# A change to a kernel

A Trainium2 kernel in Tile for eight cores. Each change is traced through the code before it is run; then its result is given, and at the end why.

## The inputs

From the reference program:

~~~python
kernel_name = 'mk_decoder_preln_d1_seqx_r8_06e241'
~~~

The reference program's inputs, by name, type and shape, before any split over the cores:

~~~text
x: bfloat16 [32, 64, 256]
ctx_1024: bfloat16 [32, 64, 128]
L0_attn_Wq: bfloat16 [256, 2048]
L0_attn_Wk: bfloat16 [256, 2048]
L0_attn_Wv: bfloat16 [256, 2048]
L0_attn_Ww: bfloat16 [256, 2048]
L0_attn_cq: bfloat16 [2048, 4]
L0_attn_ck: bfloat16 [2048, 4]
L0_attn_cv: bfloat16 [2048, 4]
L0_attn_Wf1: bfloat16 [256, 128]
L0_attn_Wf2: bfloat16 [128, 2048]
L0_attn_Wb: bfloat16 [256, 16]
L0_attn_Wg1: bfloat16 [256, 128]
L0_attn_Wg2: bfloat16 [128, 2048]
L0_attn_bg2: bfloat16 [2048]
L0_attn_norm_w: bfloat16 [128]
L0_attn_Wo: bfloat16 [2048, 256]
L0_xattn_Wq: bfloat16 [256, 2048]
L0_xattn_Wk: bfloat16 [128, 2048]
L0_xattn_Wv: bfloat16 [128, 2048]
L0_xattn_Wo: bfloat16 [2048, 256]
L0_xattn_gq: bfloat16 [128]
L0_xattn_gk: bfloat16 [128]
L0_ffn_gate_w: bfloat16 [8, 256]
L0_ffn_expert_w: bfloat16 [8, 256, 256]
L0_ffn_expert_b: bfloat16 [8, 256]
~~~

## The kernel

This version passes the check below. Lines that stand in the diff are not repeated here, as marked.

~~~python
from contextlib import ExitStack
import ml_dtypes
import numpy as np
from concourse import mybir
import concourse.bass as bass
from concourse.kernels.custom_comms.mesh import tile_mesh_allgather_device
BF = mybir.dt.bfloat16
F16 = mybir.dt.float16
F32 = mybir.dt.float32
F32R = mybir.dt.float32r
U16 = mybir.dt.uint16
ACT = mybir.ActivationFunctionType
ALU = mybir.AluOpType
AX = mybir.AxisListType
CAP = 1.0e30
SCALE = 128 ** -0.5
def input_shard_spec():
    c = ("core_a", "core_b", "hbm")
    return {"x": (c, None, None), "ctx_1024": (c, None, None)}
def _consts():
    idx = np.arange(128)
    b, s = idx // 64, idx % 64
    ch = s // 32
    same = (b[:, None] == b[None, :]) & (ch[:, None] == ch[None, :])
    ident = np.eye(128)
    m1 = np.where(same, np.where(idx[:, None] <= idx[None, :], 0.5, -0.5), 0.0)
    rb, rh, rs = idx // 64, (idx % 64) // 32, idx % 32
    base = np.where(
        b[:, None] == rb[None, :],
        np.where(s[:, None] >= 32, -0.5, np.where(s[:, None] > rs[None, :], -1.0, 0.0)),
        0.0,
    )
    sel = (b[:, None] == rb[None, :]) & (s[:, None] == rs[None, :])
    mask1 = (same & (idx[:, None] <= idx[None, :])) * 1.0
    ch_, cb_ = idx // 64, (idx % 64) // 32
    mask2 = ((rh[:, None] == ch_[None, :]) & (rb[:, None] == cb_[None, :])) * 1.0
    a = (rh[None, :] == 0) * 1.0
    cat = np.concatenate(
        [ident, m1, base * a, base * (1 - a), sel * a, sel * (1 - a), np.ones((128, 128))], axis=1
    ).astype(ml_dtypes.bfloat16)
    f = np.concatenate([np.eye(128), mask1 * (SCALE / 4), mask2 * (SCALE / 4), np.full((128, 32), -0.5)], axis=1).astype(np.float32)
    pm = np.concatenate([np.tile(mask1, (1, 4)), np.tile(mask2, (1, 2))], axis=1).astype(np.uint16)
    return cat, pm, f
def kernel(tc, ins, outs):
    nc = tc.nc
    V, S, G, T = nc.vector, nc.scalar, nc.gpsimd, nc.tensor
    out = outs[0]
    cat, pm, fc = _consts()
    cat_d = nc.inline_tensor(cat, name="kc_cat")
    pm_d = nc.inline_tensor(pm, name="kc_pm")
    fc_d = nc.inline_tensor(fc, name="kc_f")
# ... lines 52 to 62 stand in the diff
            return wp.tile(shape, dt, name=name, tag=tag or name)
        last_ln = [None]
        def act(o, i, f, **kw):
            ins_ = S.activation(o, i, f, **kw)
            if f in (ACT.Exp, ACT.Tanh):
                tc.add_manual_dep(ins_.ins, last_ln[0].ins.name,
                                  mybir.DependencyInfo(mybir.DependencyClass.NoSync, mybir.DependencyReason.DATA), reason="table order")
            return ins_
        S.preload_act_table_set("natural_log_exp_and_others")
        xs = P([128, 2, 256], BF, "xs")
        nc.sync.dma_start(out=xs[:], in_=ins["x"][:, :, :].rearrange("b s d -> (b s) d").rearrange("(a p) d -> p a d", p=128))
        cst = P([128, 896], BF, "cst")
        nc.scalar.dma_start(out=cst[:], in_=cat_d[:, :])
        ident, m1, m2a, m2b, sela, selb, ones = [cst[:, i * 128:(i + 1) * 128] for i in range(7)]
        def ld2(key, n, name):
            t = P([128, 2, n], BF, name)
            nc.sync.dma_start(out=t[:], in_=ins[key][:, :].rearrange("(a p) n -> p a n", p=128))
            return t
        wf1 = ld2("L0_attn_Wf1", 128, "wf1")
        wf2 = [W([128, 512], BF, "wf2") for _ in range(4)]
        for c in range(2):
            nc.sync.dma_start(out=wf2[c][:], in_=ins["L0_attn_Wf2"][:, c * 512:(c + 1) * 512])
        cr = P([16, 3, 512], BF, "cr")
        for i, k in enumerate(("cv", "ck", "cq")):
            nc.scalar.dma_start(out=cr[:, i, :], in_=ins["L0_attn_" + k][:, :].rearrange("(h p) i -> h (p i)", p=128))
        br = P([16, 128], BF, "br")
        nc.scalar.dma_start(out=br[:], in_=ins["L0_attn_bg2"][:].rearrange("(h p) -> h p", p=128))
        wq = [{k: W([128, 2, 512], BF, "W" + k) for k in "wkqv"} for _ in range(4)]
        def loadW(r):
            for k in "wkqv":
                nc.sync.dma_start(out=wq[r][k][:], in_=ins["L0_attn_W" + k][:, r * 512:(r + 1) * 512].rearrange("(a p) n -> p a n", p=128))
        loadW(0)
        for c in range(2, 4):
            nc.sync.dma_start(out=wf2[c][:], in_=ins["L0_attn_Wf2"][:, c * 512:(c + 1) * 512])
        wg1 = ld2("L0_attn_Wg1", 128, "wg1")
        wb = ld2("L0_attn_Wb", 16, "wb")
        wg2 = [W([128, 512], BF, "wg2") for _ in range(4)]
        nc.sync.dma_start(out=wg2[0][:], in_=ins["L0_attn_Wg2"][:, 0:512])
        fcs = P([128, 416], F32, "fcs")
        nc.sync.dma_start(out=fcs[:], in_=fc_d[:, :])
        eyef, mk1, mk2, mhalf = fcs[:, 0:128], fcs[:, 128:256], fcs[:, 256:384], fcs[:, 384:416]
        pmk = P([128, 768], U16, "pmk")
        nc.sync.dma_start(out=pmk[:], in_=pm_d[:, :])
        vr = P([3, 128], BF, "vr")
        for i, k in enumerate(("L0_attn_norm_w", "L0_xattn_gq", "L0_xattn_gk")):
            nc.sync.dma_start(out=vr[i:i + 1, :], in_=ins[k][:].rearrange("(a p) -> a p", a=1))
        for r in range(1, 4):
            loadW(r)
            nc.sync.dma_start(out=wg2[r][:], in_=ins["L0_attn_Wg2"][:, r * 512:(r + 1) * 512])
        wo = P([128, 16, 256], BF, "wo")
        nc.sync.dma_start(out=wo[:], in_=ins["L0_attn_Wo"][:, :].rearrange("(h p) n -> p h n", p=128))
        cx = P([128, 2, 128], BF, "cx")
        nc.sync.dma_start(out=cx[:], in_=ins["ctx_1024"][:, :, :].rearrange("b s d -> (b s) d").rearrange("(a p) d -> p a d", p=128))
        xwkv = P([128, 2, 2048], BF, "xwkv")
        nc.sync.dma_start(out=xwkv[:, 0], in_=ins["L0_xattn_Wk"][:, :])
        nc.sync.dma_start(out=xwkv[:, 1], in_=ins["L0_xattn_Wv"][:, :])
        xwk, xwv = xwkv[:, 0], xwkv[:, 1]
        xwq = []
        for c, k in enumerate("wkqv"):
            t = W([128, 2, 512], BF, "xwq", "W" + k)
            nc.sync.dma_start(out=t[:], in_=ins["L0_xattn_Wq"][:, c * 512:(c + 1) * 512].rearrange("(a p) n -> p a n", p=128))
            xwq.append(t)
        xwo = P([128, 16, 256], BF, "xwo")
        nc.sync.dma_start(out=xwo[:], in_=ins["L0_xattn_Wo"][:, :].rearrange("(h p) n -> p h n", p=128))
        eb = P([8, 256], BF, "eb")
        nc.sync.dma_start(out=eb[:], in_=ins["L0_ffn_expert_b"][:, :])
        gw8 = P([8, 256], BF, "gw8")
        nc.sync.dma_start(out=gw8[:], in_=ins["L0_ffn_gate_w"][:, :])
        one = P([128, 1], F32, "one")
        V.memset(one[:], 1.0)
        def layernorm(src, dst, a, tag):
            s6 = W([128, 6], F32, "s6" + tag)
            mv = W([128, 2], F32, "mv" + tag)
            V.bn_stats(s6[:], src)
            V.bn_aggr(mv[:], s6[:])
            V.tensor_scalar(mv[:, 1:2], mv[:, 1:2], 1e-5, None, op0=ALU.add)
# ... lines 139 to 145 stand in the diff
        id16 = P([128, 128], F16, "id16")
        V.tensor_copy(id16[:], ident)
        hT = P([128, 2, 256], F16, "hT")
        for a in range(2):
            hn = W([128, 256], F16, "hn")
# ... lines 151 to 157 stand in the diff
            V.tensor_copy(d[:], p[:, 0:256])
            return d
        f1T = rank1(wf1, "f1T")
        l = P([128, 2, 2048], F16, "l")
# ... lines 162 to 168 stand in the diff
                V.tensor_scalar(u[:], u[:], 1.0e19, None, op0=ALU.min)
# ... lines 170 to 182 stand in the diff
        V.tensor_scalar(bgh[:], pv_[:, 0:16], 0.5, None, op0=ALU.mult)
        nrm = P([128, 4], F32, "nrm")
        V.tensor_copy(nrm[:, 0:3], pv_[:, 16:19])
# ... lines 186 to 192 stand in the diff
        beta = P([128, 2, 16], F32, "beta")
        bv = beta[:].rearrange("p a h -> p (a h)")
        act(bv, pb[:, 0:32], ACT.Tanh, scale=0.5)
        V.tensor_scalar(bv, bv, 0.5, 0.5, op0=ALU.mult, op1=ALU.add)
        pads = []
        for i in range(4):
            t = P([128, 2, 4, 68], F16, f"pad{i}")
            V.memset(t[:], 0.0)
            pads.append(t)
        npad = [0]
        c1 = P([128, 2, 16], F32, "c1")
        c1b = P([128, 2, 16], F16, "c1b")
        c2 = P([128, 2, 8], F32, "c2")
        rd = {}
        CW = {"w": "cv", "v": "cv", "q": "cq", "k": "ck"}
        def conv_round(r):
            qk = {k: W([128, 4, 256], F16, "c" + k) for k in "wkqv"}
# ... lines 210 to 274 stand in the diff
            r2 = P([128, 4, 128], F16, f"r2m{i}")
            r1 = P([128, 4, 128], F16, f"r1m{i}")
            V.memset(a2[:].bitcast(F32), 0.0)
            V.memset(r2[:], 0.0)
            V.memset(r1[:], 0.0)
            zp.append((a2, r2, r1))
        acc1 = ps2.tile([128, 2, 256], F32, name="acc1", tag="acc")
        nz = [0]
        def half2(ap):
# ... lines 284 to 295 stand in the diff
            G.tensor_tensor(mc1[:], mk1.unsqueeze(1).to_broadcast([128, 4, 128]), c1[:, a, hs].unsqueeze(2).to_broadcast([128, 4, 128]), op=ALU.mult)
            mc2 = W([128, 2, 128], F32, "mc2")
            c2b = c2[:, a, r * 2:r * 2 + 2].unsqueeze(2).to_broadcast([128, 2, 128])
            G.tensor_tensor(mc2[:], mk2.unsqueeze(1).to_broadcast([128, 2, 128]), c2b, op=ALU.mult)
            lh = l[:, a, sl].rearrange("p (g j m) -> p g j m", g=2, j=2)
            px = pt("px")
            T.matmul(px[:], m1, l[:, a, sl], start=True, stop=True)
# ... lines 303 to 308 stand in the diff
            pA = pt("pA")
            for h in range(4):
                T.matmul(pA[:, h * 128:(h + 1) * 128], qk["k"][:, h, tok], qk["q"][:, h, tok], start=True, stop=True)
            ex = W([128, 2, 512], F32, "ex")
            act(ex[:, 0, :], px[:], ACT.Exp)
# ... lines 314 to 319 stand in the diff
            for g in range(2):
                T.transpose(pw[:, 512 + g * 128:640 + g * 128], pair0("w", g), id16[:])
# ... lines 322 to 331 stand in the diff
                T.matmul(o, A1[:, h * 128:(h + 1) * 128], E[:, h * 128:(h + 1) * 128], start=True, stop=False)
# ... lines 333 to 350 stand in the diff
            for g in range(2):
                T.transpose(pv[:, 512 + g * 128:640 + g * 128], pair0("v", g), id16[:])
            v1 = W([128, 4, 128], F16, "v1")
# ... lines 354 to 359 stand in the diff
            for h in range(4):
# ... lines 361 to 366 stand in the diff
            pR2 = pt("pR2")
            for g in range(2):
                T.matmul(pR2[:, g * 128:(g + 1) * 128], ET[:, 512 + g * 128:640 + g * 128], half2(PT[:, 2 * g:2 * g + 2, :]), start=True, stop=True)
# ... lines 370 to 375 stand in the diff
                T.matmul(o, r1m[:, h, :], v1[:, h, :], start=True, stop=False)
# ... lines 377 to 382 stand in the diff
            G.tensor_scalar(ss[:, 4:8], ss[:, 4:8], 4e-5, None, op0=ALU.mult)
            V.scalar_tensor_tensor(ss[:, 0:4], ss[:, 0:4], 1.0 / 128, ss[:, 4:8], op0=ALU.mult, op1=ALU.add)
# ... lines 385 to 390 stand in the diff
            oT = W([128, 4, 128], F16, "oT")
            V.scalar_tensor_tensor(oT[:], pOT[:, 0:512].rearrange("p (h t) -> p h t", h=4), nw, gT[:, :, tok], op0=ALU.mult, op1=ALU.mult)
# ... lines 393 to 435 stand in the diff
        V.tensor_copy(gwT[:].rearrange("p k e -> p (k e)"), pgw[:, 0:16])
        x1 = P([128, 2, 256], F32, "x1")
        h2T = P([128, 2, 256], F16, "h2T", "hT")
        for a in range(2):
            V.tensor_tensor(x1[:, a, :], acc1[:, a, :], xs[:, a, :], op=ALU.add)
            hn2 = W([128, 256], F16, "hn2", "hn")
            layernorm(x1[:, a, :], hn2[:], a, "2")
            transpose_tok(hn2, h2T, a)
# ... lines 444 to 454 stand in the diff
                        T.matmul(p[:, j * 256:(j + 1) * 256], xwq[h // 4][:, k, (h % 4) * 128:(h % 4) * 128 + 128], h2T[:, k, :], start=(k == 0), stop=(k == 1))
# ... lines 456 to 511 stand in the diff
            V.tensor_copy(h3f[:, a].rearrange("p k t -> p (k t)"), p[:, 0:256])
            S.activation(h3T[:, a].rearrange("p k t -> p (k t)"), p[:, 0:256], ACT.Copy)
            pl = pt("pl")
            for k in range(2):
# ... lines 516 to 521 stand in the diff
            V.tensor_tensor(d2[:, 0:1], m8[:, 1:2], m8[:, 0:1], op=ALU.subtract)
            act(d2[:, 0:1], d2[:, 0:1], ACT.Exp)
            V.tensor_scalar(d2[:, 1:2], d2[:, 0:1], 1.0, None, op0=ALU.add)
            V.reciprocal(d2[:, 1:2], d2[:, 1:2])
# ... lines 526 to 531 stand in the diff
            pgt = pt("pgt")
# ... lines 533 to 544 stand in the diff
                for j in range(2):
                    e = e2 * 2 + j
# ... lines 547 to 552 stand in the diff
        ev = every[:].rearrange("p r (a d) -> p (r a) d", a=2)
        for i in range(2):
            nc.sync.dma_start(out=of[:, i * 8:(i + 1) * 8, :], in_=ev[:, i * 8:(i + 1) * 8, :])
~~~

## The check

Each version is built for the chip and then run in the instruction-level simulator with its race detector on. The run must end, and the outputs must be finite and agree with the reference within bounds. A version can fail by a data race, a semaphore race, a deadlock, NaN or inf, wrong values, a read of memory that it has not written, or a refusal by the build. The simulator fills memory that was never written with NaN and refuses most reads of bytes that still belong to an earlier tile. Tile gives a tile its slot at its first write; tiles of one tag take their slots in the order in which the code first writes them, while other ready work may be reordered; a deadlock over slots is found when the kernel is built.

## Change 1, to the kernel above

~~~diff
--- before.py
+++ after.py
@@ -52,11 +52,27 @@
     with ExitStack() as st:
         cp = st.enter_context(tc.tile_pool(name="const", bufs=1))
         wp = st.enter_context(tc.tile_pool(name="work", bufs=2))
-        ps = st.enter_context(tc.tile_pool(name="ps", bufs=7, space=bass.MemoryType.PSUM))
+        psA = st.enter_context(tc.tile_pool(name="psA", bufs=2, space=bass.MemoryType.PSUM))
+        psB = st.enter_context(tc.tile_pool(name="psB", bufs=2, space=bass.MemoryType.PSUM))
+        psC = st.enter_context(tc.tile_pool(name="psC", bufs=3, space=bass.MemoryType.PSUM))
         ps2 = st.enter_context(tc.tile_pool(name="ps2", bufs=1, space=bass.MemoryType.PSUM))
-        def pt(name, dt=F32):
-            n = 512 if dt in (F32, F32R) else 1024
-            return ps.tile([128, n], dt, tag="ps", name=name)
+        def mkpt(pool, tag):
+            def f(name, dt=F32):
+                n = 512 if dt in (F32, F32R) else 1024
+                return pool.tile([128, n], dt, tag=tag, name=name + tag)
+            return f
+        ptA, ptB, ptC = mkpt(psA, "A"), mkpt(psB, "B"), mkpt(psC, "C")
+        pts = (ptA, ptB)
+        def run(*gens):
+            gens = [list(g) if isinstance(g, tuple) else [g, 1] for g in gens]
+            while gens:
+                for g in list(gens):
+                    for _ in range(g[1]):
+                        try:
+                            next(g[0])
+                        except StopIteration:
+                            gens.remove(g)
+                            break
         def P(shape, dt, name, tag=None):
             return cp.tile(shape, dt, name=name, tag=tag or name)
         def W(shape, dt, name, tag=None):
@@ -139,7 +155,7 @@
             G.tensor_tensor(mv[:, 1:2], mv[:, 1:2], mhalf[:, 0:1], op=ALU.pow)
             V.tensor_scalar(dst, src, mv[:, 0:1], mv[:, 1:2], op0=ALU.subtract, op1=ALU.mult)
         def transpose_tok(hn, d, a):
-            p = pt("ptr", F16)
+            p = pts[a]("ptr", F16)
             for k in range(2):
                 T.transpose(p[:, k * 128:(k + 1) * 128], hn[:, k * 128:(k + 1) * 128], id16[:])
             V.tensor_copy(d[:, :, a * 128:(a + 1) * 128], p[:, 0:256].rearrange("p (k t) -> p k t", k=2))
@@ -151,7 +167,7 @@
             layernorm(xs[:, a, :], hn[:], a, "1")
             transpose_tok(hn, hT, a)
         def rank1(w, name):
-            p = pt("pr" + name)
+            p = ptC("pr" + name)
             for k in range(2):
                 T.matmul(p[:, 0:256], w[:, k, :], hT[:, k, :], start=(k == 0), stop=(k == 1))
             d = P([128, 256], F16, name)
@@ -162,7 +178,7 @@
         for c in range(4):
             for a in range(2):
                 sl = slice(c * 512, (c + 1) * 512)
-                p = pt("pz")
+                p = pts[a]("pz")
                 T.matmul(p[:], f1T[:, a * 128:(a + 1) * 128], wf2[c][:], start=True, stop=True)
                 u = W([128, 512], F32, "u", "sc")
                 S.activation(u[:], p[:], ACT.Exp, scale=-1.0)
@@ -170,13 +186,13 @@
                 last_ln[0] = S.activation(l[:, a, sl], u[:], ACT.Ln, bias=one[:])
         cw = {}
         for i, k in enumerate(("cv", "ck", "cq")):
-            p = pt("pcw", BF)
+            p = ptC("pcw", BF)
             v = cr[:, i, :].rearrange("h (p i) -> h i p", i=4)
             for j in range(4):
                 T.transpose(p[:, j * 16:(j + 1) * 16], v[:, j, :], ident[0:16, 0:16])
             cw[k] = P([128, 16, 4], BF, "cw" + k)
             V.tensor_copy(cw[k][:], p[:, 0:64].rearrange("p (i h) -> p h i", i=4))
-        pv_ = pt("pvec", BF)
+        pv_ = ptC("pvec", BF)
         T.transpose(pv_[:, 0:16], br[:], ident[0:16, 0:16])
         T.transpose(pv_[:, 16:19], vr[:], ident[0:3, 0:3])
         bgh = P([128, 16], F32, "bgh")
@@ -186,7 +202,7 @@
         V.tensor_scalar(nrm[:, 3:4], nrm[:, 1:2], nrm[:, 2:3], SCALE, op0=ALU.mult, op1=ALU.mult)
         nw, gqk = nrm[:, 0:1], nrm[:, 3:4]
         g1T = rank1(wg1, "g1T")
-        pb = pt("pb")
+        pb = ptC("pb")
         for a in range(2):
             for k in range(2):
                 T.matmul(pb[:, a * 16:(a + 1) * 16], hT[:, k, a * 128:(a + 1) * 128], wb[:, k, :], start=(k == 0), stop=(k == 1))
@@ -210,65 +226,87 @@
             gT = W([128, 4, 256], F16, "gT")
             sub = {k: W([128, 2, 4, 2, 32], F16, "sub" + k) for k in "wkv"}
             rd[r] = (qk, gT, sub)
-            pss = pt("pss")
-            for hp in range(2):
+            hs = slice(r * 4, r * 4 + 4)
+            rn = W([128, 2, 4], F32, "rn")
+            diags = {}
+            def mkdiag(hp, k):
                 h0 = r * 4 + hp * 2
-                diag = {}
-                for k in ("cv", "ck", "cq"):
-                    diag[k] = W([128, 8, 128], BF, "dg" + k)
-                    G.affine_select(
-                        diag[k][:], cw[k][:, h0:h0 + 2, :].rearrange("p h i -> p (h i)").unsqueeze(2).to_broadcast([128, 8, 128]),
-                        pattern=[[0, 8], [-1, 128]], compare_op=ALU.is_equal, fill=0.0, base=0, channel_multiplier=1)
-                for k in "wkqv":
-                    p = pt("pp")
+                d = diags[hp, k] = W([128, 8, 128], BF, "dg" + k)
+                G.affine_select(
+                    d[:], cw[k][:, h0:h0 + 2, :].rearrange("p h i -> p (h i)").unsqueeze(2).to_broadcast([128, 8, 128]),
+                    pattern=[[0, 8], [-1, 128]], compare_op=ALU.is_equal, fill=0.0, base=0, channel_multiplier=1)
+            def proj(hp, k):
+                p = ptC("pp")
+                for j in range(2):
+                    for kk in range(2):
+                        T.matmul(p[:, j * 256:(j + 1) * 256], wq[r][k][:, kk, (hp * 2 + j) * 128:(hp * 2 + j + 1) * 128], hT[:, kk, :],
+                                 start=(kk == 0), stop=(kk == 1))
+                pad = pads[npad[0] % 4]
+                npad[0] += 1
+                src = p[:].rearrange("p (j b t) -> p j b t", j=2, b=4)
+                if r == 0 or k == "q":
+                    V.tensor_copy(pad[:, :, :, 4:68], src)
+                else:
+                    S.activation(pad[:, :, :, 4:68], src, ACT.Copy)
+                return pad
+            def taps(hp, k, pad):
+                pc = ptC("pc")
+                for j in range(2):
+                    for i in range(4):
+                        T.matmul(pc[:, j * 256:(j + 1) * 256], diags[hp, CW[k]][:, j * 4 + i, :], pad[:, j, :, 1 + i:65 + i],
+                                 start=(i == 0), stop=(i == 3))
+                th = W([128, 512], F32, "th")
+                act(th[:], pc[:], ACT.Tanh, scale=0.5)
+                V.scalar_tensor_tensor(qk[k][:, hp * 2:hp * 2 + 2, :].rearrange("p h t -> p (h t)"), th[:], 1.0, pc[:],
+                                       op0=ALU.add, op1=ALU.mult)
+                if k in sub:
+                    G.tensor_copy(sub[k][:, hp], qk[k][:, hp * 2:hp * 2 + 2, :].rearrange("p j (b t) -> p b j t", b=4)[:, :, :, 0:32])
+            def ssq(hp):
+                w2 = W([128, 2, 256], BF, "w2")
+                V.tensor_tensor(w2[:], qk["w"][:, hp * 2:hp * 2 + 2, :], qk["w"][:, hp * 2:hp * 2 + 2, :], op=ALU.mult)
+                pss = ptC("pss")
+                for a in range(2):
                     for j in range(2):
-                        for kk in range(2):
-                            T.matmul(p[:, j * 256:(j + 1) * 256], wq[r][k][:, kk, (hp * 2 + j) * 128:(hp * 2 + j + 1) * 128], hT[:, kk, :],
-                                     start=(kk == 0), stop=(kk == 1))
-                    pad = pads[npad[0] % 4]
-                    npad[0] += 1
-                    src = p[:].rearrange("p (j b t) -> p j b t", j=2, b=4)
-                    if k in "wq":
-                        V.tensor_copy(pad[:, :, :, 4:68], src)
-                    else:
-                        S.activation(pad[:, :, :, 4:68], src, ACT.Copy)
-                    pc = pt("pc")
-                    for j in range(2):
-                        for i in range(4):
-                            T.matmul(pc[:, j * 256:(j + 1) * 256], diag[CW[k]][:, j * 4 + i, :], pad[:, j, :, 1 + i:65 + i],
-                                     start=(i == 0), stop=(i == 3))
-                    th = W([128, 512], F32, "th")
-                    act(th[:], pc[:], ACT.Tanh, scale=0.5)
-                    V.scalar_tensor_tensor(qk[k][:, hp * 2:hp * 2 + 2, :].rearrange("p h t -> p (h t)"), th[:], 1.0, pc[:],
-                                           op0=ALU.add, op1=ALU.mult)
-                    if k in sub:
-                        G.tensor_copy(sub[k][:, hp], qk[k][:, hp * 2:hp * 2 + 2, :].rearrange("p j (b t) -> p b j t", b=4)[:, :, :, 0:32])
-                    if k == "w":
-                        w2 = W([128, 2, 256], BF, "w2")
-                        G.tensor_tensor(w2[:], qk["w"][:, hp * 2:hp * 2 + 2, :], qk["w"][:, hp * 2:hp * 2 + 2, :], op=ALU.mult)
-                        for a in range(2):
-                            for j in range(2):
-                                c = a * 4 + hp * 2 + j
-                                T.matmul(pss[:, c:c + 1], w2[:, j, a * 128:(a + 1) * 128], ones[:, 0:1], start=True, stop=True)
-                p = pt("pg")
+                        c = a * 2 + j
+                        T.matmul(pss[:, c:c + 1], w2[:, j, a * 128:(a + 1) * 128], ones[:, 0:1], start=True, stop=True)
+                V.tensor_scalar(rn[:, :, hp * 2:hp * 2 + 2], pss[:, 0:4].rearrange("p (a j) -> p a j", a=2), 4e-6, None, op0=ALU.add)
+            def gate(hp):
+                p = ptC("pg")
                 for j in range(2):
                     T.matmul(p[:, j * 256:(j + 1) * 256], wg2[r][:, (hp * 2 + j) * 128:(hp * 2 + j + 1) * 128], g1T[:], start=True, stop=True)
                 for j in range(2):
-                    act(gT[:, hp * 2 + j, :], p[:, j * 256:(j + 1) * 256], ACT.Tanh, scale=0.5, bias=bgh[:, h0 + j:h0 + j + 1])
+                    h = r * 4 + hp * 2 + j
+                    act(gT[:, hp * 2 + j, :], p[:, j * 256:(j + 1) * 256], ACT.Tanh, scale=0.5, bias=bgh[:, h:h + 1])
                 gv = gT[:, hp * 2:hp * 2 + 2, :].rearrange("p h t -> p (h t)")
                 G.tensor_scalar(gv, gv, 0.5, 0.5, op0=ALU.mult, op1=ALU.add)
-            hs = slice(r * 4, r * 4 + 4)
-            rn = W([128, 2, 4], F32, "rn")
+            units = [(hp, k) for hp in range(2) for k in "wkqv"]
+            prev = None
+            for n, (hp, k) in enumerate(units):
+                if k == "w":
+                    for kk in ("cv", "ck", "cq"):
+                        mkdiag(hp, kk)
+                pad = proj(hp, k)
+                if prev is not None:
+                    taps(*prev)
+                    if prev[1] == "k":
+                        ssq(prev[0])
+                prev = (hp, k, pad)
+                yield
+            taps(*prev)
+            yield
             rv = rn[:].rearrange("p a h -> p (a h)")
-            V.tensor_scalar(rv, pss[:, 0:8], 4e-6, None, op0=ALU.add)
             G.tensor_tensor(rv, rv, mhalf[:, 0:8], op=ALU.pow)
             G.tensor_tensor(c1[:, :, hs], rn[:], beta[:, :, hs], op=ALU.mult)
             G.tensor_copy(c1b[:, :, hs], c1[:, :, hs])
-            pc2 = pt("pc2")
+            gate(0)
+            yield
+            pc2 = ptC("pc2")
             cpair = c1b[:, :, hs].rearrange("p a (g j) -> p a g j", j=2)
             T.matmul(pc2[:, 0:4], sela, cpair[:, :, :, 0], start=True, stop=False)
             T.matmul(pc2[:, 0:4], selb, cpair[:, :, :, 1], start=False, stop=True)
             V.tensor_copy(c2[:, :, r * 2:r * 2 + 2], pc2[:, 0:4].rearrange("p (a g) -> p a g", a=2))
+            gate(1)
+            yield
         zp = []
         for i in range(2):
             a2 = P([128, 4, 128], F32R, f"a2m{i}")
@@ -284,12 +322,12 @@
             return ap.rearrange("p g (b t) -> p g b t", b=2)[:, :, :, 32:64]
         def attn_group(r, a):
             qk, gT, sub = rd[r]
+            pt = pts[a]
             h0 = r * 4
             hs = slice(h0, h0 + 4)
             sl = slice(h0 * 128, (h0 + 4) * 128)
             tok = slice(a * 128, (a + 1) * 128)
-            a2m, r2m, r1m = zp[nz[0] % 2]
-            nz[0] += 1
+            a2m, r2m, r1m = zp[a]
             def pair0(k, g):
                 return sub[k][:, g, 2 * a:2 * a + 2].rearrange("p b j t -> p (b j t)")
             mc1 = W([128, 4, 128], F32, "mc1")
@@ -303,6 +341,7 @@
             px2 = pt("px2")
             T.matmul(px2[:, 0:256], m2a, lh[:, :, 0, :], start=True, stop=False)
             T.matmul(px2[:, 0:256], m2b, lh[:, :, 1, :], start=False, stop=True)
+            yield
             for g in range(2):
                 T.matmul(px2[:, 256 + g * 128:384 + g * 128], pair0("k", g), half2(qk["q"][:, 2 * g:2 * g + 2, tok]), start=True, stop=True,
                          skip_group_check=True)
@@ -314,6 +353,7 @@
             act(ex[:, 1, :], px[:], ACT.Exp, scale=-1.0)
             ex2 = W([128, 256], F32, "ex2")
             act(ex2[:], px2[:, 0:256], ACT.Exp)
+            yield
             pw = pt("pw", F16)
             for h in range(4):
                 T.transpose(pw[:, h * 128:(h + 1) * 128], qk["w"][:, h, tok], id16[:])
@@ -322,10 +362,12 @@
             E = W([128, 768], F32R, "E")
             V.scalar_tensor_tensor(E[:, 0:512], ex[:, 0, :], CAP, pw[:, 0:512], op0=ALU.min, op1=ALU.mult)
             V.tensor_tensor(E[:, 512:768], ex2[:], pw[:, 512:768], op=ALU.mult)
+            yield
             A1 = W([128, 512], F32R, "A1")
             V.tensor_tensor(A1[:], pA[:], mc1[:].rearrange("p h t -> p (h t)"), op=ALU.mult)
             V.tensor_tensor(half2(a2m[:]), px2[:, 256:512].rearrange("p (g b t) -> p g b t", g=4, b=2),
                             mc2[:].rearrange("p g (j b t) -> p (g j) b t", j=2, b=2), op=ALU.mult)
+            yield
             pS = pt("pS")
             for h in range(4):
                 o = pS[:, h * 128:(h + 1) * 128]
@@ -333,18 +375,21 @@
                 T.matmul(o, a2m[:, h, :], E[:, 512 + (h // 2) * 128:640 + (h // 2) * 128], start=False, stop=True)
             sc = W([128, 4, 128], F32, "sc")
             V.scalar_tensor_tensor(sc[:].rearrange("p h t -> p (h t)"), ex[:, 1, :], CAP, pS[:], op0=ALU.min, op1=ALU.mult)
+            yield
             mx = W([128, 4], F32, "mx")
             V.tensor_reduce(mx[:], sc[:], axis=AX.X, op=ALU.max, negate=True)
             sm = W([128, 4], F32, "sm")
             aw = W([128, 4, 128], F16, "aw")
             for h in range(4):
                 act(aw[:, h, :], sc[:, h, :], ACT.Exp, bias=mx[:, h:h + 1], accum_out=sm[:, h:h + 1])
+            yield
             ET = W([128, 768], F32R, "ET")
             for lo, hi in ((0, 512), (512, 768)):
                 pET = pt("pET")
                 for c in range(lo, hi, 128):
                     T.transpose(pET[:, c - lo:c - lo + 128], E[:, c:c + 128].bitcast(F32), eyef)
                 S.activation(ET[:, lo:hi], pET[:, 0:hi - lo], ACT.Copy)
+            yield
             pv = pt("pv", F16)
             for h in range(4):
                 T.transpose(pv[:, h * 128:(h + 1) * 128], qk["v"][:, h, tok], id16[:])
@@ -354,6 +399,7 @@
             v2 = W([128, 2, 128], F16, "v2")
             V.tensor_tensor(v1[:], pv[:, 0:512].rearrange("p (h d) -> p h d", h=4), c1[:, a, hs].unsqueeze(2).to_broadcast([128, 4, 128]), op=ALU.mult)
             V.tensor_tensor(v2[:], pv[:, 512:768].rearrange("p (h d) -> p h d", h=2), c2b, op=ALU.mult)
+            yield
             Pt = W([128, 512], F32R, "Pt")
             V.scalar_tensor_tensor(Pt[:], ex[:, 1, :], CAP, aw[:].rearrange("p h t -> p (h t)"), op0=ALU.min, op1=ALU.mult)
             pPT = pt("pPT")
@@ -361,6 +407,7 @@
                 T.transpose(pPT[:, h * 128:(h + 1) * 128], Pt[:, h * 128:(h + 1) * 128].bitcast(F32), eyef)
             PT = W([128, 4, 128], F32R, "PT")
             V.tensor_copy(PT[:].rearrange("p h t -> p (h t)"), pPT[:])
+            yield
             pR = pt("pR")
             for h in range(4):
                 T.matmul(pR[:, h * 128:(h + 1) * 128], ET[:, h * 128:(h + 1) * 128], PT[:, h, :], start=True, stop=True)
@@ -370,6 +417,7 @@
             V.copy_predicated(r1m[:].rearrange("p h t -> p (h t)"), pmk[:, 0:512], pR[:])
             V.tensor_tensor(half2(r2m[:]), pR2[:, 0:256].rearrange("p (g b t) -> p g b t", g=4, b=2),
                             pmk[:, 512:768].rearrange("p (g b t) -> p g b t", g=4, b=2), op=ALU.mult)
+            yield
             pO = pt("pO")
             for h in range(4):
                 o = pO[:, h * 128:(h + 1) * 128]
@@ -377,6 +425,7 @@
                 T.matmul(o, r2m[:, h, :], v2[:, h // 2, :], start=False, stop=True)
             sq = W([128, 4, 128], BF, "sq")
             S.activation(sq[:].rearrange("p h t -> p (h t)"), pO[:], ACT.Square)
+            yield
             ss = W([128, 8], F32, "ss")
             V.tensor_reduce(ss[:, 0:4], sq[:], axis=AX.X, op=ALU.add)
             G.tensor_tensor(ss[:, 4:8], sm[:], sm[:], op=ALU.mult)
@@ -385,6 +434,7 @@
             G.tensor_tensor(ss[:, 0:4], ss[:, 0:4], mhalf[:, 0:4], op=ALU.pow)
             og = W([128, 4, 128], F16, "og")
             V.tensor_tensor(og[:], pO[:].rearrange("p (h d) -> p h d", h=4), ss[:, 0:4].unsqueeze(2).to_broadcast([128, 4, 128]), op=ALU.mult)
+            yield
             pOT = pt("pOT", F16)
             for h in range(4):
                 T.transpose(pOT[:, h * 128:(h + 1) * 128], og[:, h, :], id16[:])
@@ -393,43 +443,50 @@
             for h in range(4):
                 T.matmul(acc1[:, a, :], oT[:, h, :], wo[:, h0 + h, :], start=(r == 0 and h == 0 and a == 0), stop=(r == 3 and h == 3 and a == 1),
                          skip_group_check=True)
+        kx = P([128, 16, 256], F16, "kx")
+        vx = P([128, 4, 8, 128], F16, "vx")
+        def kv_x():
+            pcx = ptC("pcx", BF)
+            for a in range(2):
+                T.transpose(pcx[:, a * 128:(a + 1) * 128], cx[:, a, :], ident)
+            cT = P([128, 256], BF, "cT")
+            V.tensor_copy(cT[:], pcx[:, 0:256])
+            for c in range(4):
+                for a in range(2):
+                    p = ptC("pkx")
+                    T.matmul(p[:], cT[:, a * 128:(a + 1) * 128], xwk[:, c * 512:(c + 1) * 512], start=True, stop=True)
+                    k2 = W([128, 4, 128], BF, "k2", "sq")
+                    S.activation(k2[:].rearrange("p h d -> p (h d)"), p[:], ACT.Square)
+                    kr = W([128, 4], F32, "kr")
+                    V.tensor_reduce(kr[:], k2[:], axis=AX.X, op=ALU.add)
+                    V.tensor_scalar(kr[:], kr[:], 1.0 / 128, 1e-5, op0=ALU.mult, op1=ALU.add)
+                    G.tensor_tensor(kr[:], kr[:], mhalf[:, 0:4], op=ALU.pow)
+                    kn = W([128, 4, 128], F16, "kn", "og")
+                    V.tensor_tensor(kn[:], p[:].rearrange("p (h d) -> p h d", h=4), kr[:].unsqueeze(2).to_broadcast([128, 4, 128]), op=ALU.mult)
+                    pk = ptC("pkT", F16)
+                    for h in range(4):
+                        T.transpose(pk[:, h * 128:(h + 1) * 128], kn[:, h, :], id16[:])
+                    S.activation(kx[:, c * 4:c * 4 + 4, a * 128:(a + 1) * 128], pk[:, 0:512].rearrange("p (h t) -> p h t", h=4), ACT.Copy)
+                    yield
+            xwv_v = xwv.rearrange("p (g j d) -> p g j d", j=2, d=128)
+            for b in range(4):
+                for half in range(2):
+                    p = ptC("pvx")
+                    for j in range(2):
+                        T.matmul(p[64 * j:64 * j + 64, :], cT[:, b * 64:(b + 1) * 64], xwv_v[:, half * 4:half * 4 + 4, j, :], start=True, stop=True)
+                    S.activation(vx[:, b, half * 4:half * 4 + 4, :].rearrange("p g d -> p (g d)"), p[:], ACT.Copy)
+                    yield
+        run(conv_round(0))
         for r in range(4):
-            conv_round(r)
-            for a in range(2):
-                attn_group(r, a)
-        pcx = pt("pcx", BF)
-        for a in range(2):
-            T.transpose(pcx[:, a * 128:(a + 1) * 128], cx[:, a, :], ident)
-        cT = P([128, 256], BF, "cT")
-        V.tensor_copy(cT[:], pcx[:, 0:256])
-        kx = P([128, 16, 256], F16, "kx")
-        for c in range(4):
-            for a in range(2):
-                p = pt("pkx")
-                T.matmul(p[:], cT[:, a * 128:(a + 1) * 128], xwk[:, c * 512:(c + 1) * 512], start=True, stop=True)
-                k2 = W([128, 4, 128], BF, "k2", "sq")
-                S.activation(k2[:].rearrange("p h d -> p (h d)"), p[:], ACT.Square)
-                kr = W([128, 4], F32, "kr")
-                V.tensor_reduce(kr[:], k2[:], axis=AX.X, op=ALU.add)
-                V.tensor_scalar(kr[:], kr[:], 1.0 / 128, 1e-5, op0=ALU.mult, op1=ALU.add)
-                G.tensor_tensor(kr[:], kr[:], mhalf[:, 0:4], op=ALU.pow)
-                kn = W([128, 4, 128], F16, "kn", "og")
-                V.tensor_tensor(kn[:], p[:].rearrange("p (h d) -> p h d", h=4), kr[:].unsqueeze(2).to_broadcast([128, 4, 128]), op=ALU.mult)
-                pk = pt("pkT", F16)
-                for h in range(4):
-                    T.transpose(pk[:, h * 128:(h + 1) * 128], kn[:, h, :], id16[:])
-                S.activation(kx[:, c * 4:c * 4 + 4, a * 128:(a + 1) * 128], pk[:, 0:512].rearrange("p (h t) -> p h t", h=4), ACT.Copy)
-        vx = P([128, 4, 8, 128], F16, "vx")
-        xwv_v = xwv.rearrange("p (g j d) -> p g j d", j=2, d=128)
-        for b in range(4):
-            for half in range(2):
-                p = pt("pvx")
-                for j in range(2):
-                    T.matmul(p[64 * j:64 * j + 64, :], cT[:, b * 64:(b + 1) * 64], xwv_v[:, half * 4:half * 4 + 4, j, :], start=True, stop=True)
-                S.activation(vx[:, b, half * 4:half * 4 + 4, :].rearrange("p g d -> p (g d)"), p[:], ACT.Copy)
+            g = [attn_group(r, 0), attn_group(r, 1)]
+            if r < 3:
+                g.append(conv_round(r + 1))
+            else:
+                g.append(kv_x())
+            run(*g)
         ew = P([128, 8, 2, 256], BF, "ew", "xwkv")
         nc.sync.dma_start(out=ew[:], in_=ins["L0_ffn_expert_w"][:, :, :].rearrange("e (a p) n -> p e a n", p=128))
-        pgw = pt("pgw", BF)
+        pgw = ptC("pgw", BF)
         for k in range(2):
             T.transpose(pgw[:, k * 8:(k + 1) * 8], gw8[:, k * 128:(k + 1) * 128], ident[0:8, 0:8])
         gwT = P([128, 2, 8], F32, "gwT")
@@ -444,11 +501,11 @@
         qx = P([128, 16, 256], F16, "qx", "l")
         rq = P([128, 2, 16], F32, "rq")
         acc2 = ps2.tile([128, 2, 256], F32, name="acc2", tag="acc")
-        for hh in range(2):
+        def qx_half(hh):
             h0 = hh * 8
-            pq1 = pt("pq1")
+            pq1 = None
             for hp in range(hh * 4, hh * 4 + 4):
-                p = pt("pqx")
+                p = ptC("pqx")
                 for j in range(2):
                     h = hp * 2 + j
                     for k in range(2):
@@ -456,56 +513,71 @@
                 V.tensor_scalar(qx[:, hp * 2:hp * 2 + 2, :].rearrange("p h t -> p (h t)"), p[:], gqk, None, op0=ALU.mult)
                 q2 = W([128, 2, 256], BF, "q2", "sq")
                 S.activation(q2[:].rearrange("p h t -> p (h t)"), p[:], ACT.Square)
+                if pq1 is None:
+                    pq1 = ptC("pq1")
                 for j in range(2):
                     for a in range(2):
                         c = a * 8 + (hp - hh * 4) * 2 + j
                         T.matmul(pq1[:, c:c + 1], q2[:, j, a * 128:(a + 1) * 128], ones[:, 0:1], start=True, stop=True)
+                yield
             rqs = rq[:, :, h0:h0 + 8]
             V.tensor_scalar(rqs, pq1[:, 0:16].rearrange("p (a h) -> p a h", a=2), 1.0 / 128, 1e-5, op0=ALU.mult, op1=ALU.add)
             for a in range(2):
                 G.tensor_tensor(rq[:, a, h0:h0 + 8], rq[:, a, h0:h0 + 8], mhalf[:, 0:8], op=ALU.pow)
-            for a in range(2):
-                p = pt("psx")
-                for b in range(2):
-                    for h in range(8):
-                        T.matmul(p[64 * b:64 * b + 64, h * 64:(h + 1) * 64], qx[:, h0 + h, a * 128 + b * 64:a * 128 + b * 64 + 64],
-                                 kx[:, h0 + h, (2 * a + b) * 64:(2 * a + b) * 64 + 64], start=True, stop=True)
-                s3 = W([128, 8, 64], F32, "s3", "sc")
-                V.tensor_tensor(s3[:], p[:].rearrange("p (h s) -> p h s", h=8), rq[:, a, h0:h0 + 8].unsqueeze(2).to_broadcast([128, 8, 64]), op=ALU.mult)
-                mx = W([128, 8], F32, "mxx")
-                V.tensor_reduce(mx[:], s3[:], axis=AX.X, op=ALU.max)
-                V.tensor_tensor(s3[:], s3[:], mx[:].unsqueeze(2).to_broadcast([128, 8, 64]), op=ALU.subtract)
-                ax = W([128, 8, 64], F16, "ax", "aw")
-                act(ax[:], s3[:], ACT.Exp)
-                sm = W([128, 8], F32, "smx")
-                V.tensor_reduce(sm[:], ax[:], axis=AX.X, op=ALU.add)
-                V.reciprocal(sm[:], sm[:])
-                V.tensor_tensor(ax[:], ax[:], sm[:].unsqueeze(2).to_broadcast([128, 8, 64]), op=ALU.mult)
-                pT = pt("pxT", F16)
+            yield
+        def xunit(hh, a):
+            h0 = hh * 8
+            pt = pts[a]
+            p = pt("psx")
+            for b in range(2):
+                for h in range(8):
+                    T.matmul(p[64 * b:64 * b + 64, h * 64:(h + 1) * 64], qx[:, h0 + h, a * 128 + b * 64:a * 128 + b * 64 + 64],
+                             kx[:, h0 + h, (2 * a + b) * 64:(2 * a + b) * 64 + 64], start=True, stop=True)
+            s3 = W([128, 8, 64], F32, "s3", "sc")
+            V.tensor_tensor(s3[:], p[:].rearrange("p (h s) -> p h s", h=8), rq[:, a, h0:h0 + 8].unsqueeze(2).to_broadcast([128, 8, 64]), op=ALU.mult)
+            yield
+            mx = W([128, 8], F32, "mxx")
+            V.tensor_reduce(mx[:], s3[:], axis=AX.X, op=ALU.max)
+            V.tensor_tensor(s3[:], s3[:], mx[:].unsqueeze(2).to_broadcast([128, 8, 64]), op=ALU.subtract)
+            ax = W([128, 8, 64], F16, "ax", "aw")
+            act(ax[:], s3[:], ACT.Exp)
+            yield
+            sm = W([128, 8], F32, "smx")
+            V.tensor_reduce(sm[:], ax[:], axis=AX.X, op=ALU.add)
+            V.reciprocal(sm[:], sm[:])
+            V.tensor_tensor(ax[:], ax[:], sm[:].unsqueeze(2).to_broadcast([128, 8, 64]), op=ALU.mult)
+            yield
+            pT = pt("pxT", F16)
+            for g in range(4):
+                T.transpose(pT[:, g * 128:(g + 1) * 128], ax[:, 2 * g:2 * g + 2, :].rearrange("p h s -> p (h s)"), id16[:])
+            aT = W([128, 4, 128], F16, "aT", "og")
+            V.tensor_copy(aT[:].rearrange("p g t -> p (g t)"), pT[:, 0:512])
+            for j in range(2):
+                yield
+                po = pt("pxo")
                 for g in range(4):
-                    T.transpose(pT[:, g * 128:(g + 1) * 128], ax[:, 2 * g:2 * g + 2, :].rearrange("p h s -> p (h s)"), id16[:])
-                aT = W([128, 4, 128], F16, "aT", "og")
-                V.tensor_copy(aT[:].rearrange("p g t -> p (g t)"), pT[:, 0:512])
-                for j in range(2):
-                    po = pt("pxo")
-                    for g in range(4):
-                        for b in range(2):
-                            T.matmul(po[:, g * 128 + b * 64:g * 128 + b * 64 + 64],
-                                     vx[64 * j:64 * j + 64, 2 * a + b, hh * 4 + g, :], aT[64 * j:64 * j + 64, g, b * 64:(b + 1) * 64],
-                                     start=True, stop=True)
-                    xoT = W([128, 4, 128], F16, "xoT", "oT")
-                    S.activation(xoT[:].rearrange("p h t -> p (h t)"), po[:], ACT.Copy)
-                    for g in range(4):
-                        T.matmul(acc2[:, a, :], xoT[:, g, :], xwo[:, h0 + 2 * g + j, :], start=(a == 0 and hh == 0 and j == 0 and g == 0),
-                                 stop=(a == 1 and hh == 1 and j == 1 and g == 3), skip_group_check=True)
+                    for b in range(2):
+                        T.matmul(po[:, g * 128 + b * 64:g * 128 + b * 64 + 64],
+                                 vx[64 * j:64 * j + 64, 2 * a + b, hh * 4 + g, :], aT[64 * j:64 * j + 64, g, b * 64:(b + 1) * 64],
+                                 start=True, stop=True)
+                xoT = W([128, 4, 128], F16, "xoT", "oT")
+                S.activation(xoT[:].rearrange("p h t -> p (h t)"), po[:], ACT.Copy)
+                for g in range(4):
+                    T.matmul(acc2[:, a, :], xoT[:, g, :], xwo[:, h0 + 2 * g + j, :], start=(a == 0 and hh == 0 and j == 0 and g == 0),
+                             stop=(a == 1 and hh == 1 and j == 1 and g == 3), skip_group_check=True)
+        run(qx_half(0))
+        run(xunit(0, 0), xunit(0, 1), qx_half(1))
+        run(xunit(1, 0), xunit(1, 1))
         x2 = P([128, 2, 256], F32, "x2")
         h3f = P([128, 2, 2, 128], F32, "h3f")
         h3T = P([128, 2, 2, 128], F16, "h3T")
         fin = P([128, 2, 256], BF, "fin")
-        for a in range(2):
+        def ffn(a):
+            pt = pts[a]
             V.tensor_tensor(x2[:, a, :], acc2[:, a, :], x1[:, a, :], op=ALU.add)
             h3 = W([128, 256], F32, "h3", "A1")
             layernorm(x2[:, a, :], h3[:], a, "3")
+            yield
             p = pt("p3")
             for k in range(2):
                 T.transpose(p[:, k * 128:(k + 1) * 128], h3[:, k * 128:(k + 1) * 128], eyef)
@@ -516,6 +588,7 @@
                 T.matmul(pl[:, 0:8], h3f[:, a, k, :], gwT[:, k, :], start=(k == 0), stop=(k == 1))
             lg = W([128, 8], F32, "lg")
             V.tensor_copy(lg[:], pl[:, 0:8])
+            yield
             m8 = W([128, 8], F32, "m8")
             V.max(m8[:], lg[:])
             d2 = W([128, 2], F32, "d2")
@@ -526,6 +599,7 @@
             eg = W([128, 8], F32, "eg")
             V.tensor_scalar(eg[:], lg[:], m8[:, 0:1], None, op0=ALU.subtract)
             act(eg[:], eg[:], ACT.Exp)
+            yield
             gt = W([128, 8], F32, "gt")
             V.tensor_scalar(gt[:], lg[:], m8[:, 1:2], d2[:, 1:2], op0=ALU.is_ge, op1=ALU.mult)
             V.tensor_tensor(gt[:], gt[:], eg[:], op=ALU.mult)
@@ -533,12 +607,14 @@
             T.transpose(pgt[0:8, 0:128], gt[:], eyef)
             gtT = W([8, 128], F16, "gtT")
             V.tensor_copy(gtT[:], pgt[0:8, 0:128])
+            yield
             pbi = pt("pbi")
             T.matmul(pbi[:, 0:256], gtT[:], eb[:], start=True, stop=True)
             acc = W([128, 256], F32, "acc", "Pt")
             V.tensor_tensor(acc[:], pbi[:, 0:256], x2[:, a, :], op=ALU.add)
             acc = acc[:]
             for e2 in range(4):
+                yield
                 py = pt("py")
                 for k in range(2):
                     T.matmul(py[:], h3T[:, a, k, :], ew[:, 2 * e2:2 * e2 + 2, k, :], start=(k == 0), stop=(k == 1))
@@ -547,6 +623,7 @@
                     nxt = fin[:, a, :] if e == 7 else W([128, 256], F32, "acc", "Pt")[:]
                     V.scalar_tensor_tensor(nxt, py[:, j * 256:(j + 1) * 256], gt[:, e:e + 1], acc, op0=ALU.mult, op1=ALU.add)
                     acc = nxt
+        run(ffn(0), ffn(1))
         every = P([128, 8, 512], BF, "every", "kx")
         tile_mesh_allgather_device(tc, every[:], fin[:].rearrange("p a n -> p (a n)"), "R p f -> S p R f", replica_groups=[list(range(8))])
         of = out[:, :, :].rearrange("b s d -> (b s) d").rearrange("(r a p) d -> p (r a) d", a=2, p=128)
~~~

### Trace

**Step 1. The hunks in order.**
- Pools: `ps` (bufs=7) becomes `psA` (2), `psB` (2), `psC` (3), with tags A, B, C. `ps2` stays at 1. `run` steps generators in rotation.
- `transpose_tok` and the `pz` loop use `pts[a]`. `rank1`, `pcw`, `pvec`, `pb` and `pgw` use `ptC`.
- `conv_round` becomes a generator: `mkdiag`, `proj`, `taps`, `ssq`, `gate`. `pss` becomes one 4-column tile per `hp`, `w2` moves to Vector, and the pad copy engine changes.
- `attn_group` becomes a generator on `pts[a]` and takes `zp[a]`.
- The cross K/V work becomes `kv_x`, run beside attention round 3.
- `qx_half` and `xunit` are generators on tags C and A/B.
- `ffn(a)` is a generator, with `run(ffn(0), ffn(1))`. Its work tags include `A1` and `Pt`.

**Step 2. PSUM size.** Each `pt` tile is 512 × 4 = 2048 or 1024 × 2 = 2048 bytes, one bank. 2 + 2 + 3 + 1 = 8 banks, which is what a partition has.

**Step 3. Three live tiles on a two-slot tag?** In `attn_group`, `px` and `px2` fill both A slots, and `pA` is third. `pA` needs `px` or `px2` released. The readers of `px` are `act(ex[:, 0, :], px[:], ACT.Exp)` and the `scale=-1.0` one. They stand later in the code but need only `px` and an `ex` slot, so they can run while `pA` waits.

Fourth is `pw`, which can take the slot of `px2`. Its last reader is `V.tensor_tensor(half2(a2m[:]), px2[:, 256:512]...`, written after the `E` operations that need `pw`. That write needs `px2`, `mc2` and `a2m`, and not `pw`. It first-writes no pool tile, so as ready work it may go ahead of `E`. Then `pS` can take the slot of `pA` (freed by `A1`), the first `pET` that of `pw`, the second that of `pS` (freed by `sc`). `pv`, `pPT`, `pR`, `pR2`, `pO` and `pOT` each follow a tile whose readers do not need the newcomer. No cycle in this chain.

**Step 4. Convolution tiles.** `units` has 8 entries. At n=0 the three `mkdiag` calls and `proj(0,"w")` run, and no `taps`. At n=2 `taps` runs for k, then `ssq(0)`; at n=6 `ssq(1)`; `taps(1,"v")` comes after the loop.
- Pads: unit n writes `pads[n % 4]`, and unit n-4 was tapped at n-3.
- Diagonals: at n=4 the second `dgcv` is made while `taps(0,"v")` still needs the first; two slots hold both. The next round's first reuses the slot after that tap.
- `pss`: c = a*2 + j, and the read `"p (a j) -> p a j"` lands in `rn[:, :, hp*2:hp*2+2]`, so the indices agree. Each column is a single start/stop matmul, and `start` clears bits rather than data.

**Step 5. Does round r+1 overwrite what attention r reads?** `qk`, `gT` and `sub` have two slots per tag. Round r+1 takes the other slot, and round r-1's attention has ended in the code. `c1`, `c1b` and `c2` are written at different columns per r. `rd[r]` is set by the previous `run`.

**Step 6. Could the accumulators mix their groups?** In each rotation a=0 is emitted before a=1, so the `acc1` start (r=0, h=0, a=0) comes first in the code and its stop (r=3, h=3, a=1) last. For `acc2`, `xunit(0,0)` with j=0 precedes `xunit(0,1)`. Both halves share one bank; the Trainium skill states that matmuls complete in program order and that a matmul without `first_mm` overwrites where the bit is clear. The emitted order therefore gives the right sums.

**Step 7. `kv_x` and shared tags.** `k2` (tag `sq`) and `kn` (tag `og`) occupy its first 8 segments. Attention's `sq` is written in segment 11 and `og` in segment 12, when `kv_x` is already in its `vx` part. Each `k2` and `kn` is consumed within its segment. `ew` (tag `xwkv`) is emitted after `run(*g)` at r=3, so its wait on the old weights can be met.

**Step 8. The `Pt` tag in `ffn`: does two slots suffice for two chains?** `wp` has `bufs=2`, and `W` returns `wp.tile(shape, dt, name=name, tag=tag or name)`. The lines are:
`acc = W([128, 256], F32, "acc", "Pt")`
`nxt = fin[:, a, :] if e == 7 else W([128, 256], F32, "acc", "Pt")[:]`
`V.scalar_tensor_tensor(nxt, py[...], gt[:, e:e + 1], acc, op0=ALU.mult, op1=ALU.add)`

Before the change, one chain ran at a time. acc0 took slot 0 and n0 slot 1 while reading acc0. n1 reused slot 0, since acc0's only reader, the n0 operation, had finished. Two slots were exactly enough.

After the change, a `yield` stands before each `py`, the first included. The rotation emits:
1. `ffn(0)`: `acc` from `pbi`, call it T0, which takes one slot. It yields at e2=0.
2. `ffn(1)`: `acc`, call it T1, which takes the other slot. It yields at e2=0.
3. `ffn(0)`, e=0: first write of T2, reading T0.
4. `ffn(0)`, e=1: first write of T3, reading T2.
5. `ffn(1)`, e=0: first write of T4, reading T1.

T2 needs T0 or T1 released. T0 is read by the very operation that writes T2, so its release follows that operation. T1 is read only by the operation that writes T4. T4 comes after T2 and T3 in the tag's first-write order, and needs a slot of the same tag as well. Neither release can precede T2.

**Step 9. Can reordering free a slot?** An earlier T4 would break the tag order, and it would need a third slot too: T1 is read by T4's own operation. The only escape, the e=7 write into `fin`, is at the end of each chain. The old attention `Pt` tiles have been consumed by their `pPT` transposes, so at best both slots are free for T0 and T1. The cycle is closed on every schedule: T2's write waits for T0's release, which waits for T2's write.

**Step 10. Remaining places.** `h3` on tag `A1`, and `s6`, `mv`, `lg`, `gt`, `gtT`, `m8`, `d2` and `eg`, need one tile per chain, so two slots hold them. `s3`, `ax`, `aT` and `xoT` in `xunit` likewise. `pq1` holds one C slot while `pqx` cycles through the other two. The collective at the end is unchanged.

**Step 11. Weighing.** The PSUM rings, the accumulators and the convolution pipeline close. The interleaved `ffn` chains need three `Pt` slots where there are two, because each step holds its old accumulator while writing a new one and the other chain holds the remaining slot. This does not depend on timing and should be met while slots are assigned, before anything is simulated. The forecast is a deadlock over the `Pt` slots, found at the build.

Verdict before the run: it deadlocks (chance of passing: 4 in 100).

### Result

The version deadlocked.

~~~text
concourse.bass_interp.DeadlockException: Deadlock detected!
Tile pyA_2852 (needed by I-2853, InstMatmult from kernel.py::620) is waiting for a slot of tag 'A' of pool 'psA' (bufs=2); all of that tag's slots are held by pyA_2824, pyA_2838.
Tile acc_2827 (needed by I-2828, InstTensorScalarPtr from kernel.py::624) is waiting for a slot of tag 'Pt' of pool 'work' (bufs=2); all of that tag's slots are held by acc_2818, acc_2822.
Tile pyB_2859 (needed by I-2860, InstMatmult from kernel.py::620) is waiting for a slot of tag 'B' of pool 'psB' (bufs=2); all of that tag's slots are held by pyB_2831, pyB_2845.
If the tiles on a line above must be live at the same time, raise bufs= for their tag or give some of them another tag.
Core 0, ins I-2830, InstTensorScalarPtr from kernel.py::624 deadlocked waiting for instruction I-2828, InstTensorScalarPtr from kernel.py::624 to complete in instruction I-2830
Core 0, ins I-2835, InstTensorScalarPtr from kernel.py::624 deadlocked waiting for instruction I-2830, InstTensorScalarPtr from kernel.py::624 to start in instruction I-2835
Core 0, ins I-28
~~~

## Why change 1 failed

Another version passed the same check. Against the failing version:

~~~diff
--- before.py
+++ after.py
@@ -610,7 +610,7 @@
             yield
             pbi = pt("pbi")
             T.matmul(pbi[:, 0:256], gtT[:], eb[:], start=True, stop=True)
-            acc = W([128, 256], F32, "acc", "Pt")
+            acc = W([128, 256], F32, "acc", ("Pt", "sc")[a])
             V.tensor_tensor(acc[:], pbi[:, 0:256], x2[:, a, :], op=ALU.add)
             acc = acc[:]
             for e2 in range(4):
@@ -620,7 +620,7 @@
                     T.matmul(py[:], h3T[:, a, k, :], ew[:, 2 * e2:2 * e2 + 2, k, :], start=(k == 0), stop=(k == 1))
                 for j in range(2):
                     e = e2 * 2 + j
-                    nxt = fin[:, a, :] if e == 7 else W([128, 256], F32, "acc", "Pt")[:]
+                    nxt = fin[:, a, :] if e == 7 else W([128, 256], F32, "acc", ("Pt", "sc")[a])[:]
                     V.scalar_tensor_tensor(nxt, py[:, j * 256:(j + 1) * 256], gt[:, e:e + 1], acc, op0=ALU.mult, op1=ALU.add)
                     acc = nxt
         run(ffn(0), ffn(1))
~~~

`ffn` keeps a running sum in tiles of tag `Pt`, a tag with two slots because `wp` has `bufs=2`. Each step but the last (e == 7, into `fin`), `V.scalar_tensor_tensor(nxt, py[...], gt[:, e:e + 1], acc, ...)`, first-writes a new `Pt` tile while it reads the old one.

`run(ffn(0), ffn(1))` starts both chains. Each makes its `acc` before the `yield` that precedes its first `py`, so the two starting sums take both slots. The first step of `ffn(0)` then needs a third slot. Its own old sum is released only after that step, and the other chain's sum only by that chain's step, whose tile comes later in the tag's order. The message agrees: `acc_2827` waits while `acc_2818` and `acc_2822` hold `Pt` (the first new sum and the two starting sums: by the numbers, `pyA_2824`, the earliest `py` named, falls between the two holders and `acc_2827`). The waits for `pyA_2852` and `pyB_2859` follow, since `py` tiles are read only by those blocked steps.

The same lines stood in the passing kernel, where `for a in range(2):` emitted one chain after the other, needing two slots at once. `("Pt", "sc")[a]` in both allocations gives each chain two slots of its own, a cure. The deciding rule, first-write order within a tag, comes from the check's own description; the message confirms it.

On a chip. The build stops while the instructions are being ordered, so no program exists and nothing reaches a chip.

The trace in hindsight. The forecast was right, and by the right cause. Step 8 decided it by listing the emission order T0, T1, T2, T3, T4; step 9 closed the cycle. Recounted: T0, T1 and T2 must be live together, three tiles against two slots. The 2 + 2 + 3 + 1 = 8 banks of step 2, the tap order and pad reuse of step 4, and the segments 11 and 12 of step 7 also hold. The message names `psA` and `psB` too, but only for `py` tiles stuck behind the `Pt` steps. The passing version keeps the rings, accumulators and convolution pipeline of steps 2 to 7 unchanged, so its pass supports those closings.

To carry over. When two sequential chains are interleaved, count for each shared tag the tiles live at once over both chains; a running sum that writes a new tile while reading the old one holds two slots while it advances and one while it waits, so two such chains on one tag need at least three.
